# A change to a kernel

A Trainium2 kernel in Tile for eight cores. Each change is traced through the code before it is run; then its result is given, and at the end why.

## The inputs

From the reference program:

~~~python
kernel_name = 'mk_decoder_postln_d1_seqx_r4_c3e902'
~~~

The reference program's inputs, by name, type and shape, before any split over the cores:

~~~text
x: bfloat16 [8, 256, 512]
ctx_2048: bfloat16 [8, 256, 512]
L0_attn_slope_rate: bfloat16 [16, 1, 1]
L0_attn_Wqkv: bfloat16 [6144, 512]
L0_attn_Wg: bfloat16 [2048, 512]
L0_attn_norm_w: bfloat16 [2048]
L0_attn_Wo: bfloat16 [512, 2048]
L0_xattn_time_decay: bfloat16 [512]
L0_xattn_time_first: bfloat16 [512]
L0_ffn_w_fc: bfloat16 [2048, 512]
L0_ffn_w_proj: bfloat16 [512, 2048]
~~~

## The kernel

This version passes the check below. Parts that the changes do not touch are left out, as marked.

~~~python
import concourse.bass as bass
from concourse import mybir
from concourse.libnrt import PhysicalAddress, get_dma_mask_from_physical, logical_to_physical_core_id
BF = mybir.dt.bfloat16
F32 = mybir.dt.float32
ALU = mybir.AluOpType
ACT = mybir.ActivationFunctionType
AX = mybir.AxisListType.X
ET = mybir.EngineType
# ... lines 10 to 23 stand in the diff
        "L0_attn_Wo": (None, ALL),
        "L0_ffn_w_fc": (ALL, None),
        "L0_ffn_w_proj": (None, ALL),
    }
def flat(ap):
    return ap.rearrange("p a b -> p (a b)")
class Group:
    def __init__(self, tag, shape, dt, closers):
        self.tags = tag if isinstance(tag, tuple) else (tag,)
        self.tag, self.shape, self.dt, self.closers = None, shape, dt, closers
        self.end = 0.0
        self.t = None
class Op:
    __slots__ = ("eng", "dur", "fn", "deps", "rel", "tab", "open", "close", "prio", "start", "end", "lat", "idx", "bias", "npred", "succ", "ready", "stage")
class Planner:
    def __init__(self, bufs):
        self.ops, self.lastw, self.readers, self.bufs, self.stage = [], {}, {}, bufs, ""
    def op(self, eng, dur, fn=None, r=(), w=(), rel=0.0, tab=None, open=None, close=None, lat=0.15, after=(), bias=0.0):
        o = Op()
        o.eng, o.dur, o.fn, o.rel, o.tab, o.open, o.close, o.lat = eng, dur, fn, rel, tab, open, close, lat
        deps = set(after)
        for k in r:
            if k in self.lastw:
                deps.add(self.lastw[k])
            self.readers.setdefault(k, []).append(o)
        for k in w:
            deps.update(self.readers.pop(k, ()))
            if k in self.lastw:
                deps.add(self.lastw[k])
            self.lastw[k] = o
        deps.discard(o)
        o.deps, o.idx, o.start, o.bias, o.stage = deps, len(self.ops), None, bias, self.stage
        self.ops.append(o)
        return o
    def plan(self, bias, switch_cost=1.3, slack=0.05):
# ... lines 59 to 67 left out
        free, atab, opened = {}, None, {}
# ... lines 69 to 73 left out
        while left:
            best = None
            for e, l in avail.items():
# ... lines 77 to 80 left out
                for o in l:
                    t, tag = o.ready, None
                    if o.open is not None:
                        tb = None
                        for tg in o.open.tags:
                            gs = opened.setdefault(tg, [])
# ... lines 87 to 122 left out
            if o.close is not None:
                o.close.closers -= 1
                o.close.end = max(o.close.end, o.end + 0.1)
# ... lines 126 to 129 left out
                q.ready = max(q.ready, o.end + o.lat)
                if q.npred == 0:
                    avail.setdefault(q.eng, []).append(q)
            out.append(o)
        out.sort(key=lambda o: (o.start, o.idx))
        return out
def kernel(tc, ins, outs):
    nc = tc.nc
    out = outs[0]
    pe, dve, act, pool, sp = nc.tensor, nc.vector, nc.scalar, nc.gpsimd, nc.sync
# ... lines 140 to 146 stand in the diff
    identf = T([128, 128], F32, "identf")
    ones = T([128, 1], BF, "ones")
# ... lines 149 to 165 stand in the diff
    ginv = T([128, 2], F32, "ginv")
    rampB = T([4, 4, 128], F32, "rampB")
    w4 = T([4, 128], F32, "w4")
    tdw = T([128, 4], F32, "tdw")
# ... lines 170 to 176 stand in the diff
    x1 = [T([128, 512], F32, f"x1{i}") for i in range(2)]
    P = [T([128, 4, 129], F32, f"P{i}") for i in range(2)]
    d0 = T([128, 512], F32, "d0")
    m1 = T([128, 512], F32, "m1")
    m0 = T([128, 512], F32, "m0")
    d2 = T([128, 512], F32, "d2")
    EB = T([128, 2, 4, 129], BF, "EB")
    EV = T([128, 4, 129], BF, "EV")
    EY = T([128, 4, 128], BF, "EY")
    EQ = T([128, 2, 512], BF, "EQ")
    AB = [T([128, 2, 4, 129], BF, f"AB{i}") for i in range(2)]
    den = T([128, 4, 128], BF, "den")
# ... lines 189 to 227 stand in the diff
        if g.t is None:
            g.t = ps.tile(g.shape, g.dt, name="ps_" + g.tag, tag=g.tag, bufs=BUFS[g.tag])
        return g.t
    def c_ident():
        pool.memset(ident[:], 1.0)
        pool.affine_select(out=ident[:], in_=ident[:], compare_op=ALU.is_equal, fill=0.0, base=0,
                           pattern=[[1, 128]], channel_multiplier=-1)
    def c_idx():
        pool.iota(idx[:, 0:128], pattern=[[1, 128]], base=128, channel_multiplier=-1,
                  allow_small_or_imprecise_dtypes=True)
        pool.iota(idx[:, 128:256], pattern=[[1, 128]], base=0, channel_multiplier=-1,
                  allow_small_or_imprecise_dtypes=True)
    def c_tri():
        pool.memset(tri, 1.0)
        pool.affine_select(out=tri, in_=tri, compare_op=ALU.is_ge, fill=0.0, base=0,
# ... lines 243 to 252 left out
    def c_dve():
        dve.memset(ones[:], 1.0)
        dve.memset(sqs[:], 0.0)
        dve.memset(onesf, 1.0)
        dve.memset(nhalf[:], -0.5)
        dve.memset(pmc[:, 0:1], CLIP)
        dve.memset(pmc[:, 1:2], -CLIP)
    op("G", 0.4, c_ident, w=["ident"], rel=1.3)
    op("G", 0.4, c_idx, w=["d2"], rel=1.3)
    op("G", 0.4, c_identf, w=["identf"], rel=1.3)
    op("G", 0.4, c_tri, w=["sq0"], rel=1.3)
    op("G", 0.5, c_ramp, w=["ramp"], rel=1.3)
    op("V", 0.5, c_dve, w=["ones", "m1", "nhalf", "pmc", "sqs"])
    op("V", 0.14, lambda: dve.tensor_scalar(idx[:, 128:256], idx[:, 128:256], 0.0, None, ALU.max), r=["d2"], w=["d2"])
    def c_mem0():
        pool.memset(P[0][:, :, 0:1], NEG)
        pool.memset(EB[:, :, :, 0:1], 0.0)
        pool.memset(EV[:, :, 0:1], 0.0)
    def load(eng, fn, t, w, key, rel=0.5):
        isp = eng is sp
        op("SP" if isp else "A", 0.38 if isp else 0.1, fn, w=[key + "_i"] + list(w) + (["sp_order"] if isp else []),
           rel=rel if isp else 0.95, lat=0.0)
        op("X", 0.9, None, r=[key + "_i"], w=[key + "_x"], lat=0.0)
        op("DMA", t, None, r=[key + "_x"], w=list(w) + [key + "_d"], lat=0.7)
    def ld(eng, t, w, key, o, i):
        def f():
            with nc.allow_non_contiguous_dma(reason="small parameter vectors"):
# ... lines 280 to 290 stand in the diff
        op("X", 0.0, lambda: cc.wait_inc(cc.sems[i], 16, acquire=[dst]), r=["dma" + name], w=["ev" + name])
    def prep_rows(raw, key, on_act=False):
        g = group("w", [128, 512], BF)
        def f():
            t = opened(g)
            for c in range(4):
                pe.transpose(t[:, c * 128 : (c + 1) * 128], raw[:, c * 128 : (c + 1) * 128], ident[:])
        op("P", 0.3, f, r=[key, "ident"], w=[key + "t"], open=g)
        if on_act:
# ... lines 300 to 317 stand in the diff
            t = opened(g)
            for e in range(2):
                for b in range(4):
                    pe.transpose(t[:, e * 512 + b * 128 : e * 512 + (b + 1) * 128], raw4[:, b, e * 128 : (e + 1) * 128], ident[:])
        def cp():
            for e in range(2):
                dve.tensor_scalar(rawf[:, e * 512 : (e + 1) * 512], g.t[:, e * 512 : (e + 1) * 512],
                                  nw[:, e : e + 1], None, ALU.mult)
        op("P", 0.6, f, r=key + ["ident"], w=[key[0] + "t"], open=g)
        if scaled:
            op("V", 0.8, cp, r=[key[0] + "t", "nw"], w=key, close=g)
# ... lines 329 to 389 stand in the diff
       r=["evgam", "m1"], w=["gg"], open=gg)
    def f_gam():
        dve.tensor_reduce(gsc[:], gg.t[:].rearrange("p a b -> p b a"), AX, ALU.add)
        dve.tensor_scalar(gsc[:], gsc[:], 1.0 / (2048 * 512), None, ALU.mult)
        dve.tensor_scalar(ginv[:], gsc[:], 1e-6, None, ALU.add)
        dve.reciprocal(ginv[:], ginv[:])
    op("V", 0.8, f_gam, r=["gg"], w=["gsc", "ginv"], close=gg)
    for j, (keys, parts) in enumerate(((("fcr0", "fcr1"), [fcraw[:, 0, :], fcraw[:, 1, :]]),
                                       (("pjr", "pjr"), [pjraw[:, 0:512], pjraw[:, 512:1024]]))):
        for k, raw in zip(keys, parts):
            def f_tern(raw=raw, j=j):
                dve.tensor_scalar(m0[:], raw, ginv[:, j : j + 1], 1.0, ALU.mult, ALU.min)
                dve.tensor_scalar(m0[:], m0[:], -1.0, MAGIC, ALU.max, ALU.add)
                dve.tensor_scalar(raw, m0[:], MAGIC, None, ALU.subtract)
# ... lines 404 to 418 stand in the diff
    op("V", 0.2, f_td, r=["tdw", "tub"], w=["tdw128", "cwu"])
    op("G", 0.5, c_mem0, w=["P0c", "EBc", "EVc"], rel=6.0)
    def chunk(n, t, j):
        pl.stage = f"c{n}{t}"
# ... lines 423 to 456 stand in the diff
            for a2 in range(2 if t else 1):
                nh = 2 if t else 4
                g = group("s", [128, nh, t + 1, 128])
                si = nsd[0] % 3
                nsd[0] += 1
                h0 = hh + 2 * a2
                sd = sdb[si][:].rearrange("p (a n m) -> p a n m", a=nh, n=t + 1)
                def f_s(g=g, h0=h0, nh=nh):
                    s = opened(g)
                    for a in range(nh):
# ... lines 467 to 517 stand in the diff
        op("V", 0.6, lambda: dve.bn_stats(st1[t][:], X[:]), r=[f"x1{t}"], w=[f"st1{t}"])
        def f_mv():
            dve.bn_aggr(mv1[t][:], st1[t][:])
            dve.tensor_scalar(rs1[t][:], mv1[t][:, 1:2], 1e-5, None, ALU.add)
        op("V", 0.3, f_mv, r=[f"st1{t}"], w=[f"mv1{t}", f"rs1{t}"])
        op("G", 0.5, lambda: pool.tensor_tensor(rs1[t][:], rs1[t][:], nhalf[:, 0:1], ALU.pow), r=[f"rs1{t}"], w=[f"rs1{t}"])
        op("V", 0.46, lambda: dve.tensor_scalar(X[:], X[:], mv1[t][:, 0:1], rs1[t][:], ALU.subtract, ALU.mult),
           r=[f"rs1{t}", f"mv1{t}"], w=[f"x1{t}"])
    def wkv(t):
        pl.stage = f"wkv{t}"
        X = x1[t]
        gk = group("k", [128, 4, 128])
        gu = group("u", [128, 512], closers=2)
        Pt, ABt = P[t], AB[t]
        prev = Pt[:, :, 0:128]
        vs = vT[:, :, t * 128 : (t + 1) * 128]
# ... lines 534 to 543 left out
            op("G", 0.2, lambda: pool.tensor_tensor(Pt[:, :, 0:1], P[0][:, :, 128:129], tdw128[:].unsqueeze(2), ALU.add),
               r=["P0", "P0_0", "P0_1", "P0_2", "tdw128"], w=["P1c"])
# ... lines 546 to 550 left out
            op("V", 0.38, lambda c=c: dve.tensor_tensor_scan(Pt[:, c, 1:129], zero_bc, gk.t[:, c, :], Pt[:, c, 0:1], ALU.add, ALU.max),
               r=[f"kp{t}", f"P{t}c", "zero"], w=[f"P{t}"] if c == 3 else [f"P{t}_{c}"])
        op("V", 0.6, lambda: dve.tensor_tensor(f4(d0[:]), prev, gk.t[:], ALU.subtract),
           r=[f"P{t}", f"P{t}_0", f"P{t}_1", f"P{t}_2", f"P{t}c", f"kp{t}"], w=["d0"], close=gk)
# ... lines 555 to 559 left out
            op("V", 0.34, lambda: dve.tensor_scalar(m1[:], d0[:], -1.0, 0.0, ALU.mult, ALU.min), r=["d0"], w=["m1"])
            op("V", 0.34, lambda: dve.tensor_scalar(m0[:], d0[:], 0.0, None, ALU.min), r=["d0"], w=["m0"])
        op("G", 1.2, lambda: pool.tensor_tensor(f4(d2[:]), f4(d0[:]), cwu[:].unsqueeze(2).to_broadcast([128, 4, 128]), ALU.add),
           r=["d0", "cwu"], w=["d2"])
# ... lines 564 to 569 left out
        op("V", 0.34, lambda: dve.tensor_tensor(EV[:, :, 1:129], EB[:, 1, :, 1:129], vs, ALU.mult), r=["EB1", "vT"], w=["EV"])
        op("G", 1.1, lambda: pool.tensor_tensor(f4(EQ[:, 0, :]), f4(EQ[:, 1, :]), vs, ALU.mult), r=["EQ1", "vT"], w=["EQ0"])
        op("V", 1.12, lambda: dve.tensor_tensor_scan(flat(ABt[:, 1]), flat(EB[:, 0]), flat(EB[:, 1]), 0.0, ALU.mult, ALU.add),
           r=["EB0", "EB1", "EBc"], w=[f"AB1{t}"])
        op("V", 1.12, lambda: dve.tensor_tensor_scan(flat(ABt[:, 0]), flat(EB[:, 0]), flat(EV[:]), 0.0, ALU.mult, ALU.add),
           r=["EB0", "EV", "EBc", "EVc"], w=[f"AB0{t}"])
        op("V", 0.34, lambda: dve.tensor_tensor(den[:], EY[:], ABt[:, 1, :, 0:128], ALU.mult), r=["EY", f"AB1{t}"], w=["den"])
        op("V", 0.34, lambda: dve.tensor_tensor(den[:], den[:], f4(EQ[:, 1, :]), ALU.add), r=["EQ1"], w=["den"])
        op("A", 0.52, lambda: act.activation(d0[:], flat(den[:]), ACT.Ln), r=["den"], w=["d0"], tab="nle", lat=0.25)
        op("A", 0.52, lambda: act.activation(flat(den[:]), d0[:], ACT.Exp, scale=-1.0), r=["d0"], w=["den"], tab="nle", lat=0.25)
        op("V", 0.34, lambda: dve.tensor_tensor(EY[:], EY[:], ABt[:, 0, :, 0:128], ALU.mult), r=[f"AB0{t}"], w=["EY"])
        op("V", 0.34, lambda: dve.tensor_tensor(EY[:], EY[:], f4(EQ[:, 0, :]), ALU.add), r=["EQ0"], w=["EY"])
        op("V", 0.34, lambda: dve.tensor_tensor(EY[:], EY[:], den[:], ALU.mult), r=["den"], w=["EY"])
        def f_y():
            for c in range(4):
                pe.matmul(gu.t[:, c * 128 : (c + 1) * 128], lhsT=EY[:, c, :], rhs=ident[:], start=False, stop=(c == 3))
        op("P", 0.27, f_y, r=["EY", "ident"], w=[f"u{t}"])
        return gu
# ... lines 588 to 616 stand in the diff
            for b in range(4):
                pe.matmul(p[:, b * 128 : (b + 1) * 128], lhsT=la["sw4"][:, b : b + 1].to_broadcast([128, 128]), rhs=identf[:],
                          start=True, stop=True)
        op("P", 1.05, f, r=["sw4", "identf"], w=["swp"], open=g)
        op("A", 0.5, lambda: act.activation(la["swb"][:], g.t[:], ACT.Copy, scale=-1.0), r=["swp"], w=["swb"], close=g)
    def ln2(t, gu):
# ... lines 623 to 629 stand in the diff
        def f_ve():
            dve.tensor_scalar(S(2), S(1), 1e-5, None, ALU.add)
            dve.tensor_scalar(S(3), S(1), 1.0 + 1e-6, 1e-11, ALU.mult, ALU.add)
        op("V", 0.14, f_ve, r=[K("mv")], w=[K("ve")])
        op("G", 0.66, lambda: pool.tensor_tensor(S(2, 4), S(2, 4), nhalf[:], ALU.pow), w=[K("ve")])
        op("V", 0.46, lambda: dve.tensor_scalar(la["junk"][:], la["xb", t][:], 0.0, None, ALU.add, ALU.min, accum_out=S(7)),
           r=[K("xb")], w=[K("mn"), "junk"])
        op("V", 0.2, lambda: dve.tensor_reduce(S(8), S(6, 8), AX, ALU.max, apply_absolute_value=True), r=[K("mx"), K("mn")], w=[K("gam")])
        op("V", 0.2, lambda: dve.tensor_scalar(S(9, 11), pmc[:], S(8), None, ALU.mult), r=[K("gam"), "pmc"], w=[K("hl")])
        op("V", 0.33, lambda: dve.tensor_scalar(la["xb", t][:], la["xb", t][:], S(9), S(10), ALU.min, ALU.max), r=[K("hl")], w=[K("xb")])
        g = group("w", [128, 512], BF)
        def f():
            p = opened(g)
            for c in range(4):
                pe.transpose(p[:, c * 128 : (c + 1) * 128], la["xb", t][:, c * 128 : (c + 1) * 128], ident[:])
        op("P", 0.27, f, r=[K("xb")], w=[K("xp")], open=g)
        op("V", 0.33, lambda: dve.tensor_copy(la["x2T", t][:], g.t[:]), r=[K("xp")], w=[K("x2T")], close=g)
# ... lines 647 to 653 left out
    def ffn(t):
        pl.stage = f"fc{t}"
        S = lambda a, b=None: la["sm", t][:, a : (b or a + 1)]
        K = lambda n: f"{n}_{t}"
        H = lambda q: la["h", t][:, q * 512 : (q + 1) * 512]
        sth = lambda: la["sth", t]
        ext = lambda: la["ext", t]
# ... lines 661 to 663 left out
            def f(g=g, e=e, rg=rg):
                p = opened(g)
                for c in range(4):
                    pe.matmul(p[:], lhsT=la["x2T", t][:, c * 128 : (c + 1) * 128],
                              rhs=ev_fc[:, 4 * rg : 4 * rg + 4, e * 512 + c * 128 : e * 512 + (c + 1) * 128],
                              start=(c == 0), stop=(c == 3))
# ... lines 670 to 672 left out
            op("V", 0.34, lambda q=q: dve.tensor_scalar(la["junk"][:], H(q), 0.0, None, ALU.add, ALU.max, accum_out=ext()[:, 0, q : q + 1]),
               r=[K(f"h{q}")], w=[K(f"ex{q}"), "junk"], lat=0.05)
            op("V", 0.34, lambda q=q: dve.tensor_scalar(la["junk"][:], H(q), 0.0, None, ALU.add, ALU.min, accum_out=ext()[:, 1, q : q + 1]),
               r=[K(f"h{q}")], w=[K(f"en{q}"), "junk"], lat=0.05)
# ... lines 677 to 681 left out
        pl.stage = f"pj{t}"
# ... lines 683 to 689 left out
        for q in range(4):
            op("V", 0.33, lambda q=q: dve.tensor_scalar(H(q), H(q), S(13), S(14), ALU.min, ALU.max), r=[K("hh")], w=[K(f"h{q}")])
            g = group("w", [128, 512], BF)
            def f(g=g, q=q):
                p = opened(g)
                for c in range(4):
                    pe.transpose(p[:, c * 128 : (c + 1) * 128], H(q)[:, c * 128 : (c + 1) * 128], ident[:])
            op("P", 0.27, f, r=[K(f"h{q}")], w=[K(f"tp{q}")], open=g)
            hT = lambda q=q: flat(la["hT", t][:, 4 * q : 4 * q + 4, :])
            if q % 2 == 0 and t:
                op("V", 0.33, lambda g=g, hT=hT: dve.tensor_copy(hT(), g.t[:]), r=[K(f"tp{q}")], w=[K(f"hT{q}")], close=g)
# ... lines 701 to 703 left out
            def f(q=q):
                p = opened(ga)
                for k in range(4 * q, 4 * q + 4):
                    e, r = k // 8, k % 8
                    pe.matmul(p[:], lhsT=la["hT", t][:, k, :], rhs=ev_pj[:, r, e * 512 : (e + 1) * 512], start=(k == 0), stop=(k == 15))
            op("P", 1.05, f, r=[K(f"hT{q}"), "evpj"], w=[K("pj")], open=ga if q == 0 else None)
        def f_rh():
# ... lines 711 to 713 left out
            pool.tensor_tensor(S(16), S(16), nhalf[:, 0:1], ALU.pow)
            pool.tensor_tensor(S(16), S(16), gsc[:, 1:2], ALU.mult)
            pool.tensor_tensor(S(17), S(11), S(16), ALU.mult)
        op("V", 0.1, lambda: dve.tensor_reduce(S(16), sth()[:, 1, :], AX, ALU.add), r=[K(f"hq{q}") for q in range(4)], w=[K("rh")])
        op("G", 1.5, f_rh, r=[K("mh")], w=[K("rh")])
        op("V", 0.66, lambda: dve.scalar_tensor_tensor(la["x2", t][:], la["swb"][:], S(17), la["x2", t][:], ALU.mult, ALU.add),
           r=[K("rh"), "swb"], w=[K("x2")])
        u3 = lambda: la["u3", t][:]
        op("V", 0.66, lambda: dve.scalar_tensor_tensor(u3(), ga.t[:], S(16), la["x2", t][:], ALU.mult, ALU.add),
           r=[K("pj"), K("x2"), K("rh")], w=[K("u3")], close=ga)
        op("V", 0.6, lambda: dve.bn_stats(la["st", t][:, 6:12], u3()), r=[K("u3")], w=[K("st3")])
        def f_mv():
            dve.bn_aggr(S(18, 20), la["st", t][:, 6:12])
            dve.tensor_scalar(S(20), S(19), 1e-5, None, ALU.add)
        op("V", 0.3, f_mv, r=[K("st3")], w=[K("mv3")])
        op("G", 0.5, lambda: pool.tensor_tensor(S(20), S(20), nhalf[:, 0:1], ALU.pow), w=[K("mv3")])
        op("V", 0.46, lambda: dve.tensor_scalar(la["osb", t][:], u3(), S(18), S(20), ALU.subtract, ALU.mult), r=[K("mv3"), K("u3")], w=[K("osb")])
# ... lines 731 to 761 stand in the diff
    ln2(1, gu1)
    ffn(1)
    plan = pl.plan(BIAS)
    warm, end = {}, 0.0
    s_ops = [o for o in plan if o.open is not None and o.open.tag == "s"]
    for o in plan:
        if o.eng == "P":
            if o.start < s_ops[0].start:
                warm[o.idx] = max(0, int((o.start - max(end, 3.6)) * 0.9 / 0.43))
            elif end > s_ops[-1].end + 1.0:
                warm[o.idx] = int((o.start - end) * WARM / 0.26)
            end = o.end
    with tc.manual_schedule(engines={ET.PE, ET.DVE, ET.Activation, ET.SP, ET.Pool}):
        tab = None
        for o in plan:
            if o.eng == "A" and o.tab and o.tab != tab:
                tab = o.tab
                act.preload_act_table_set(TABLES[tab])
            if o.eng == "P":
                for _ in range(warm.get(o.idx, 0)):
                    t = ps.tile([128, 512], F32, name="ps_warm", tag="s", bufs=BUFS["s"])
                    pe.matmul(t[:], lhsT=ident[:], rhs=sqs[:], start=True, stop=True)
# ... lines 784 to 790 stand in the diff
~~~

## The check

Each version is built for the chip and then run in the instruction-level simulator with its race detector on. The run must end, and the outputs must be finite and agree with the reference within bounds. A version can fail by a data race, a semaphore race, a deadlock, NaN or inf, wrong values, a read of memory that it has not written, or a refusal by the build. The simulator fills memory that was never written with NaN and refuses most reads of bytes that still belong to an earlier tile. Tile gives a tile its slot at its first write; tiles of one tag take their slots in the order in which the code first writes them, while other ready work may be reordered; a deadlock over slots is found when the kernel is built.

## Change 1, to the kernel above

~~~diff
--- before.py
+++ after.py
@@ -10,14 +10,14 @@
 ALL = ("core_a", "core_b", "hbm")
 NEG = -1e38
 WARM = 0.6
-BIAS = {'cq11': -1.9, 'wkv1': 0.7, 'ck10': 6.6, 'cv01': -27.3, 'attn0': 11.4, 'cq00': 0.1, 'fc0': -1.1, 'cg10': 15.7, 'cv11': 1.1, 'cg01': -2.4, 'cv10': 2.1, 'ln20': 17.6, 'cq10': -7.9, 'ck01': 7.7, 'cq01': 14.4, 'wop': -6.7, 'ck00': 0.6, 'wo0': 8.1, 'wo1': -0.9, 'cg11': 1.6}
+BIAS = {}
 MAGIC = 12582912.0
 CLIP = (128.0 - 1e-6) / 128.0
 TABLES = {"nle": "natural_log_exp_and_others", "silu": "silu_and_others", "gelu": "gelu_and_others"}
 def input_shard_spec():
     return {
-        "x": (ALL, None, None),
         "ctx_2048": (ALL, None, None),
+        "L0_attn_slope_rate": (ALL, None, None),
         "L0_attn_Wqkv": (ALL, None),
         "L0_attn_Wg": (ALL, None),
         "L0_attn_norm_w": (ALL,),
@@ -140,7 +140,6 @@
     groups = [list(range(8))]
     keep = tc.alloc_tile_pool(name="keep", bufs=1, side="left")
     ps = tc.alloc_tile_pool(name="ps", bufs=1, space=bass.MemoryType.PSUM)
-    fr = tc.alloc_tile_pool(name="fr", bufs=1, side="right")
     def T(shape, dt, name, p=keep):
         return p.tile(shape, dt, name=name)
     ident = T([128, 128], BF, "ident")
@@ -149,17 +148,17 @@
     nhalf = T([128, 2], F32, "nhalf")
     pmc = T([128, 2], F32, "pmc")
     xt = T([128, 2, 512], BF, "xt")
-    xT = T([128, 4, 256], BF, "xT")
+    xT = T([128, 4, 2, 8, 128], BF, "xT")
     vT = T([128, 4, 256], BF, "vT")
     qT = T([128, 16, 256], BF, "qT")
     kT = T([128, 16, 256], BF, "kT")
     vv = T([128, 2, 16, 128], BF, "vv")
-    GT = T([128, 2, 16, 128], BF, "GT")
-    ev_g = [T([128, 8, 512], BF, f"evg{i}") for i in range(2)]
+    pay = [[T([128, 8, 130], BF, f"pay{t}{e}") for e in range(2)] for t in range(2)]
+    rec = [T([128, 2, 8, 130], BF, f"rec{t}") for t in range(2)]
     ev_wo = T([128, 8, 1024], BF, "evwo")
     ev_fc = T([128, 8, 1024], BF, "evfc")
     ev_pj = T([128, 8, 1028], BF, "evpj")
-    D = T([128, 16, 2, 128], BF, "D")
+    D = T([128, 2, 2, 128], BF, "D")
     gam_all = T([128, 8, 2], F32, "gam_all")
     gam_mine = T([128, 2], F32, "gam_mine")
     gsc = T([128, 2], F32, "gsc")
@@ -170,7 +169,6 @@
     tdw128 = T([128, 4], F32, "tdw128")
     cwu = T([128, 4], F32, "cwu")
     sq = [T([128, 512], BF, f"sq{i}") for i in range(2)]
-    sqa = T([128, 512], F32, "sqa")
     sqs = T([128, 512], BF, "sqs")
     sdb = [T([128, 512], BF, f"sd{i}") for i in range(3)]
     rm = [T([128, 1], F32, f"rm{i}") for i in range(2)]
@@ -189,39 +187,51 @@
     st1 = [T([128, 6], F32, f"st1{i}") for i in range(2)]
     mv1 = [T([128, 2], F32, f"mv1{i}") for i in range(2)]
     rs1 = [T([128, 1], F32, f"rs1{i}") for i in range(2)]
-    ev_qkv = [T([128, 8, 512], BF, f"evf{i}", fr) for i in range(6)]
-    wr = [T([128, 2, 512], BF, f"wr{i}", fr) for i in range(3)]
-    fcraw = T([128, 2, 512], BF, "fcraw", fr)
-    pjraw = T([128, 1028], BF, "pjraw", fr)
-    nwb = T([128, 2], BF, "nwb", fr)
-    nw = T([128, 2], F32, "nw", fr)
-    slb = T([128, 16], BF, "slb", fr)
-    nsl = T([128, 16], F32, "nsl", fr)
-    tdb = T([128, 4], BF, "tdb", fr)
-    td4 = T([4, 128], BF, "td4", fr)
-    tub = T([128, 4], BF, "tub", fr)
+    la = {}
+    for t in range(2):
+        for nm, shape, dt in (("osb", [128, 512], BF), ("ov", [128, 7, 512], BF), ("xb", [128, 512], BF),
+                              ("x2T", [128, 512], BF), ("x2", [128, 512], F32), ("h", [128, 2048], BF),
+                              ("hT", [128, 16, 128], BF), ("u3", [128, 512], F32), ("sth", [128, 2, 4], F32),
+                              ("ext", [128, 2, 4], F32), ("sm", [128, 24], F32), ("st", [128, 12], F32)):
+            la[nm, t] = T(shape, dt, f"{nm}{t}")
+    for nm, shape, dt in (("junk", [128, 512], BF), ("junka", [128, 512], BF), ("sw4", [128, 4], F32), ("swb", [128, 512], F32)):
+        la[nm] = T(shape, dt, nm)
+    fcraw = T([128, 2, 512], BF, "fcraw")
+    pjraw = T([128, 1028], BF, "pjraw")
+    nwb = T([128, 2], BF, "nwb")
+    nw = T([128, 2], F32, "nw")
+    slb = T([128, 2], BF, "slb")
+    nsl = T([128, 2], F32, "nsl")
+    tdb = T([128, 4], BF, "tdb")
+    td4 = T([4, 128], BF, "td4")
+    tub = T([128, 4], BF, "tub")
+    as_bf = lambda t: t[:].bitcast(BF)
+    halves = lambda a: [a[:, 0:512], a[:, 512:1024]]
+    hT1 = flat(la["hT", 1][:])
+    wraw = [hT1[:, i * 512 : (i + 1) * 512] for i in range(4)] + halves(as_bf(la["x2", 1])) + halves(as_bf(la["u3", 1]))
+    woraw, ctxraw = as_bf(la["x2", 0]), as_bf(la["u3", 0])
+    xraw = [[la["h", 0][:, 0:1024], la["h", 0][:, 1024:2048], flat(la["hT", 0][:])[:, 0:1024], flat(la["hT", 0][:])[:, 1024:2048]],
+            [la["h", 1][:, 0:1024], la["h", 1][:, 1024:2048], as_bf(x1[0]), as_bf(x1[1])]]
+    xkey = [[["h0_0", "h1_0"], ["h2_0", "h3_0"], ["hT0_0", "hT1_0"], ["hT2_0", "hT3_0"]],
+            [["h0_1", "h1_1"], ["h2_1", "h3_1"], ["x10"], ["x11"]]]
     tri = sq[0][:, 0:128]
     idx = d2
     onesf = m1[:, 0:128]
     pj4 = pjraw[:, 0:1024].rearrange("p (b c) -> p b c", b=4)
-    wo4 = flat(wr[0][:]).rearrange("p (b c) -> p b c", b=4)
-    ctx = wr[2]
+    wo4 = woraw.rearrange("p (b c) -> p b c", b=4)
     wq, wg = ins["L0_attn_Wqkv"], ins["L0_attn_Wg"]
-    pieces = [("q0", wq, 0, wr[0][:, 0, :]), ("k0", wq, 1, wr[0][:, 1, :]), ("v0", wq, 2, wr[1][:, 0, :]),
-              ("g0", wg, 0, wr[1][:, 1, :]), ("q1", wq, 3, wr[2][:, 0, :]), ("k1", wq, 4, wr[2][:, 1, :]),
-              ("v1", wq, 5, wr[1][:, 0, :]), ("g1", wg, 1, wr[1][:, 1, :])]
-    rawkey = {"q0": "wr00", "k0": "wr01", "v0": "wr10", "g0": "wr11", "q1": "wr20", "k1": "wr21", "v1": "wr10", "g1": "wr11"}
-    ev = dict(q0=ev_qkv[0], k0=ev_qkv[1], v0=ev_qkv[2], q1=ev_qkv[3], k1=ev_qkv[4], v1=ev_qkv[5], g0=ev_g[0], g1=ev_g[1])
+    pieces = [("q0", wq, 0), ("k0", wq, 1), ("v0", wq, 2), ("g0", wg, 0),
+              ("q1", wq, 3), ("k1", wq, 4), ("v1", wq, 5), ("g1", wg, 1)]
+    W = {p[0]: wraw[i] for i, p in enumerate(pieces)}
     cc_cm = tc.collective(
         replica_groups=groups,
-        shared_outs=[e[:] for e in ev_qkv + ev_g + [ev_wo, ev_fc, ev_pj]] + [gam_all[:]],
-        sems=12,
+        shared_outs=[e[:] for e in [ev_wo, ev_fc, ev_pj] + rec + [la["ov", t] for t in range(2)]] + [gam_all[:]],
+        sems=10,
     )
     cc = cc_cm.__enter__()
     BUFS = {"w": 3, "s": 2, "k": 1, "u": 1, "a": 1}
     pl = Planner(BUFS)
     op = pl.op
-    la = {}
     def group(tag, shape, dt=F32, closers=1):
         return Group(tag, shape, dt, closers)
     def opened(g):
@@ -280,11 +290,15 @@
                 eng.dma_start(out=o, in_=i)
         return load(eng, f, t, w, key)
     def ldw(i):
-        n, src, b, raw = pieces[i]
-        ld(sp, 0.4, [rawkey[n]], n, raw, src[b * 128 : (b + 1) * 128, :])
+        n, src, b = pieces[i]
+        ld(sp, 0.4, ["W" + n], n, W[n], src[b * 128 : (b + 1) * 128, :])
+    def ldx(t, i):
+        ld(act, 0.75, xkey[t][i], f"xr{t}{i}", xraw[t][i].rearrange("p (b c) -> p b c", b=2),
+           ins["x"][2 * i : 2 * i + 2, t * 128 : (t + 1) * 128, :].rearrange("b p c -> p b c"))
     lanes = []
-    def send(name, i, dst, src, keys, t):
-        o = op("G", 0.08, lambda: cc.remote_dma_broadcast_einops(dst, src, remote_sem=cc.sems[i], repeat="R p f -> S p R f"),
+    def send(name, i, dst, src, keys, t, **how):
+        how = how or {"repeat": "R p f -> S p R f"}
+        o = op("G", 0.08, lambda: cc.remote_dma_broadcast_einops(dst, src, remote_sem=cc.sems[i], **how),
                r=keys, w=["snd" + name], lat=0.5, after=[lanes[-4]] if len(lanes) >= 4 else [])
         x = op("DMA", t, None, r=["snd" + name] + keys, w=["dma" + name], lat=0.5)
         lanes.append(x)
@@ -300,18 +314,28 @@
             op("A", 0.48, lambda: act.activation(raw, g.t[:], ACT.Copy), r=[key + "t"], w=[key], close=g)
         else:
             op("V", 0.33, lambda: dve.tensor_copy(raw, g.t[:]), r=[key + "t"], w=[key], close=g)
-    def prep_x(src, key, dst, dkey, on_act=False):
+    def prep_ctx():
         g = group("w", [128, 4, 256], BF)
+        src = ctxraw.rearrange("p (t c) -> p t c", t=2)
         def f():
             t = opened(g)
             for c in range(4):
                 for tt in range(2):
                     pe.transpose(t[:, c, tt * 128 : (tt + 1) * 128], src[:, tt, c * 128 : (c + 1) * 128], ident[:])
-        op("P", 0.6, f, r=[key, "ident"], w=[key + "t"], open=g)
-        if on_act:
-            op("A", 0.75, lambda: act.activation(dst[:], g.t[:], ACT.Copy), r=[key + "t"], w=[dkey], close=g)
+        op("P", 0.6, f, r=["u3_0", "ident"], w=["ctxt"], open=g)
+        op("A", 0.75, lambda: act.activation(vT[:], g.t[:], ACT.Copy), r=["ctxt"], w=["vT"], close=g)
+    def prep_x(t, i):
+        g = group(("w", "a", "u", "k"), [128, 4, 2, 128], BF)
+        def f():
+            p = opened(g)
+            for c in range(4):
+                for b in range(2):
+                    pe.transpose(p[:, c, b, :], xraw[t][i][:, b * 512 + c * 128 : b * 512 + (c + 1) * 128], ident[:])
+        op("P", 0.55, f, r=xkey[t][i] + ["ident"], w=[f"xt{t}{i}"], open=g)
+        if i % 2:
+            op("A", 0.9, lambda: act.activation(xT[:, :, t, 2 * i : 2 * i + 2, :], g.t[:], ACT.Copy), r=[f"xt{t}{i}"], w=[f"xT{t}{i}"], close=g)
         else:
-            op("V", 0.6, lambda: dve.tensor_copy(dst[:], g.t[:]), r=[key + "t"], w=[dkey], close=g)
+            op("V", 0.6, lambda: dve.tensor_copy(xT[:, :, t, 2 * i : 2 * i + 2, :], g.t[:]), r=[f"xt{t}{i}"], w=[f"xT{t}{i}"], close=g)
     def prep_cols(raw4, rawf, key, scaled):
         g = group("w", [128, 1024], BF)
         def f():
@@ -329,61 +353,63 @@
         else:
             op("A", 0.75, lambda: act.activation(rawf, g.t[:], ACT.Copy), r=[key[0] + "t"], w=key, close=g)
     ldw(0)
-    ld(act, 0.8, ["xt"], "x", xt[:], ins["x"][0].rearrange("(t p) c -> p t c", p=128))
-    ld(sp, 0.1, ["slb"], "slb", slb[:], ins["L0_attn_slope_rate"].rearrange("h a b -> (a b) h").to_broadcast([128, 16]))
+    ldx(0, 0)
+    ldx(0, 1)
     ldw(1)
+    ldw(2)
+    ldw(3)
+    ldx(0, 2)
+    ldx(0, 3)
+    ld(sp, 0.1, ["slb"], "slb", slb[:], ins["L0_attn_slope_rate"].rearrange("h a b -> (a b) h").to_broadcast([128, 2]))
     ld(sp, 0.1, ["tdb"], "tdb", tdb[:], ins["L0_xattn_time_decay"].rearrange("(c p) -> p c", p=128))
     ld(sp, 0.05, ["td4"], "td4", td4[:], ins["L0_xattn_time_decay"].rearrange("(c p) -> c p", p=128))
-    ldw(2)
-    prep_rows(pieces[0][3], "wr00")
-    def prep_send(i):
-        n, _, _, raw = pieces[i]
-        send(n, i, ev[n][:], raw, [rawkey[n]], 2.95)
-    prep_send(0)
-    op("V", 0.08, lambda: dve.tensor_scalar(nsl[:], slb[:], -1.0, None, ALU.mult), r=["slb"], w=["nsl"])
-    prep_x(xt, "xt", xT, "xT")
-    ld(sp, 0.1, ["nwb"], "nw", nwb[:], ins["L0_attn_norm_w"].rearrange("(e p) -> p e", p=128))
-    ld(sp, 0.2, ["tub"], "tu", tub[:], ins["L0_xattn_time_first"].rearrange("(c p) -> p c", p=128))
-    ldw(3)
     ldw(4)
     ldw(5)
+    ldw(6)
+    ldw(7)
+    ld(sp, 0.1, ["nwb"], "nw", nwb[:], ins["L0_attn_norm_w"].rearrange("(e p) -> p e", p=128))
+    ld(sp, 0.8, ["x2_0"], "wo", wo4, ins["L0_attn_Wo"].rearrange("(b p) c -> p b c", p=128))
     ld(sp, 0.8, ["fcr0", "fcr1"], "fc", fcraw[:], ins["L0_ffn_w_fc"].rearrange("(e p) c -> p e c", p=128))
     ld(sp, 0.8, ["pjr"], "pj", pj4, ins["L0_ffn_w_proj"].rearrange("(b p) c -> p b c", p=128))
-    for i in range(1, 6):
-        prep_rows(pieces[i][3], rawkey[pieces[i][0]])
-        prep_send(i)
+    for i in range(4):
+        ldx(1, i)
+    ld(sp, 0.2, ["tub"], "tu", tub[:], ins["L0_xattn_time_first"].rearrange("(c p) -> p c", p=128))
+    ld(sp, 0.8, ["u3_0"], "ctx", ctxraw.rearrange("p (t c) -> p t c", t=2), ins["ctx_2048"][0].rearrange("(t p) c -> p t c", p=128))
+    def f_own():
+        pid = sp.partition_id()
+        sp.dma_start(out=xt[:], in_=ins["x"][bass.ds(pid, 1), :, :].rearrange("o (t p) c -> p (o t) c", p=128))
+    load(sp, f_own, 0.8, ["xt"], "x")
+    for i, (n, _, _) in enumerate(pieces):
+        prep_rows(W[n], "W" + n)
+        if i == 0:
+            prep_x(0, 0)
+            prep_x(0, 1)
+        elif i == 3:
+            prep_x(0, 2)
+            prep_x(0, 3)
+    for i in range(4):
+        prep_x(1, i)
+    op("V", 0.08, lambda: dve.tensor_scalar(nsl[:], slb[:], -1.0, None, ALU.mult), r=["slb"], w=["nsl"])
     op("A", 0.1, lambda: act.activation(tdw[:], tdb[:], ACT.Exp), r=["tdb"], w=["tdw", "texp"], tab="nle")
     op("A", 0.2, lambda: act.activation(w4[:], td4[:], ACT.Exp), r=["td4"], w=["w4", "texp"], tab="nle")
-    for e, (tmp, tkeys) in enumerate(((GT, [f"g0{t}{j}" for t in range(2) for j in range(2)]),
-                                      (vv, [f"v0{t}{j}" for t in range(2) for j in range(2)]))):
-        arg = tmp[:].rearrange("p t h m -> p (t h m)").bitcast(F32).rearrange("p (h c) -> p h c", h=8)
-        for r in range(8):
-            op("V", 0.26, lambda r=r, e=e, arg=arg: dve.tensor_scalar(arg[:, r, :], idx[:, 0:256], nsl[:, 2 * r + e : 2 * r + e + 1], None, ALU.mult),
-               r=["d2", "nsl"], w=[f"Da{e}{r}"])
-        op("A", 1.2, lambda e=e, arg=arg: act.activation(D[:, 8 * e : 8 * e + 8, :, :].rearrange("p h k m -> p h (k m)"), arg, ACT.Exp),
-           r=[f"Da{e}{r}" for r in range(8)] + ["texp"], w=[f"Dr{e}"] + tkeys, tab="nle")
     for e in range(2):
-        op("V", 0.6, lambda e=e: dve.tensor_tensor(D[:, 8 * e : 8 * e + 8, 1, :], D[:, 8 * e : 8 * e + 8, 1, :],
-                                                   tri.unsqueeze(1).to_broadcast([128, 8, 128]), ALU.mult),
-           r=[f"Dr{e}", "sq0"], w=[f"D{e}"])
+        op("V", 0.26, lambda e=e: dve.tensor_scalar(d0[:, 256 * e : 256 * e + 256], idx[:, 0:256], nsl[:, e : e + 1], None, ALU.mult),
+           r=["d2", "nsl"], w=[f"Da{e}", "d0"])
+    op("A", 0.5, lambda: act.activation(D[:].rearrange("p h k m -> p (h k m)"), d0[:], ACT.Exp),
+       r=["Da0", "Da1", "d0", "texp"], w=["Dr"], tab="nle")
+    op("V", 0.2, lambda: dve.tensor_tensor(D[:, :, 1, :], D[:, :, 1, :], tri.unsqueeze(1).to_broadcast([128, 2, 128]), ALU.mult),
+       r=["Dr", "sq0"], w=["D"])
     pl.stage = "gam"
     op("V", 1.14, lambda: dve.tensor_reduce(gam_mine[:, 0:1], flat(fcraw[:]), AX, ALU.add, apply_absolute_value=True),
        r=["fcr0", "fcr1"], w=["gm"])
     op("V", 1.14, lambda: dve.tensor_reduce(gam_mine[:, 1:2], pjraw[:, 0:1024], AX, ALU.add, apply_absolute_value=True),
        r=["pjr"], w=["gm"])
-    send("gam", 8, gam_all[:], gam_mine[:], ["gm"], 0.1)
+    send("gam", 4, gam_all[:], gam_mine[:], ["gm"], 0.1)
     pl.stage = ""
-    ld(sp, 0.8, ["wr00", "wr01"], "wo", wo4, ins["L0_attn_Wo"].rearrange("(b p) c -> p b c", p=128))
-    ldw(6)
-    ldw(7)
-    for i in (6, 7):
-        prep_rows(pieces[i][3], rawkey[pieces[i][0]])
-        prep_send(i)
     pl.stage = "wop"
     op("V", 0.07, lambda: dve.tensor_scalar(nw[:], nwb[:], 0.5, None, ALU.mult), r=["nwb"], w=["nw"])
-    prep_cols(wo4, flat(wr[0][:]), ["wr00", "wr01"], True)
-    send("wo", 9, ev_wo[:], flat(wr[0][:]), ["wr00", "wr01"], 5.9)
-    ld(sp, 0.8, ["wr20", "wr21"], "ctx", ctx[:], ins["ctx_2048"][0].rearrange("(t p) c -> p t c", p=128))
+    prep_cols(wo4, woraw, ["x2_0"], True)
+    send("wo", 5, ev_wo[:], woraw, ["x2_0"], 5.9)
     pl.stage = "tern"
     gg = group("w", [128, 8, 2])
     op("P", 0.2, lambda: pe.matmul(flat(opened(gg)[:]), lhsT=onesf, rhs=flat(gam_all[:]), start=True, stop=True),
@@ -404,15 +430,15 @@
             op("V", 1.2, f_tern, r=["ginv"], w=[k, "m0"])
     for e in range(2):
         prep_rows(fcraw[:, e, :], f"fcr{e}", True)
-    send("fc", 10, ev_fc[:], flat(fcraw[:]), ["fcr0", "fcr1"], 5.9)
+    send("fc", 6, ev_fc[:], flat(fcraw[:]), ["fcr0", "fcr1"], 5.9)
     def f_rows():
         with nc.allow_low_precision("sums of at most 256 ternary values are exact in bf16"):
             dve.tensor_reduce(pjraw[:, 1024:1028], pj4, AX, ALU.add)
     op("V", 1.14, f_rows, r=["pjr"], w=["pjs"])
     prep_cols(pj4, pjraw[:, 0:1024], ["pjr"], False)
-    send("pj", 11, ev_pj[:], pjraw[:], ["pjr", "pjs"], 5.9)
+    send("pj", 7, ev_pj[:], pjraw[:], ["pjr", "pjs"], 5.9)
     pl.stage = "ctx"
-    prep_x(ctx, "wr20", vT, "vT", True)
+    prep_ctx()
     def f_td():
         dve.tensor_scalar(tdw128[:], tdw[:], -128.0, None, ALU.mult)
         dve.tensor_tensor(cwu[:], tdw[:], tub[:], ALU.subtract)
@@ -423,34 +449,35 @@
         kind, e = n[0], int(n[1])
         ts = slice(t * 128, (t + 1) * 128)
         hh = e * 8 + 4 * j
-        g = group(("w", "a", "u", "k") if e == 0 else "w", [128, 4, 128])
-        src = ev[n]
+        g = group(("w", "a", "u", "k") if t == 0 else "w", [128, 4, 128])
+        wt = W[n]
         def f():
             p = opened(g)
             if kind == "v":
-                for c in range(4):
-                    pe.matmul(p[:], lhsT=xT[:, c, ts], rhs=src[:, 4 * j : 4 * j + 4, c * 128 : (c + 1) * 128],
-                              start=(c == 0), stop=(c == 3))
-            else:
                 for a in range(4):
                     for c in range(4):
-                        pe.matmul(p[:, a, :], lhsT=src[:, 4 * j + a, c * 128 : (c + 1) * 128],
-                                  rhs=xT[:, c, ts], start=(c == 0), stop=(c == 3))
+                        pe.matmul(p[:, a, :], lhsT=xT[:, c, t, 4 * j + a, :], rhs=wt[:, c * 128 : (c + 1) * 128],
+                                  start=(c == 0), stop=(c == 3))
+            else:
+                for c in range(4):
+                    pe.matmul(p[:], lhsT=wt[:, c * 128 : (c + 1) * 128], rhs=xT[:, c, t, 4 * j : 4 * j + 4, :],
+                              start=(c == 0), stop=(c == 3))
         def ev_f():
             p = g.t
             if kind == "g":
-                act.activation(GT[:, t, hh : hh + 4, :], p[:], ACT.Tanh, scale=0.5)
+                act.activation(pay[t][e][:, 4 * j : 4 * j + 4, 0:128], p[:], ACT.Tanh, scale=0.5)
             else:
                 dst = {"q": qT[:, hh : hh + 4, ts], "k": kT[:, hh : hh + 4, ts], "v": vv[:, t, hh : hh + 4, :]}[kind]
                 act.activation(dst, p[:], ACT.Silu)
-        op("P", 1.05, f, r=["ev" + n, "xT"], w=[f"pc{n}{t}{j}"], open=g)
+        op("P", 1.05, f, r=["W" + n, f"xT{t}{2 * j}", f"xT{t}{2 * j + 1}"], w=[f"pc{n}{t}{j}"], open=g)
         op("A", 0.5, ev_f, r=[f"pc{n}{t}{j}"], w=[f"{n}{t}{j}"], close=g, tab="silu")
     nsd = [0]
-    def attn(t):
-        pl.stage = f"attn{t}"
+    def attn(t, e):
+        pl.stage = f"attn{t}{e}"
         ts = slice(t * 128, (t + 1) * 128)
-        for c4 in range(4):
-            e, j = c4 // 2, c4 % 2
+        gss = group("w", [128, 8], closers=1)
+        P_ = pay[t][e]
+        for j in range(2):
             hh = e * 8 + 4 * j
             go = group("w", [128, 4, 128], closers=2)
             qk = [f"g{e}{t}{j}", f"q{e}{t}{j}"] + [f"k{e}{n}{j}" for n in range(t + 1)]
@@ -467,51 +494,53 @@
                         for n in range(t + 1):
                             pe.matmul(s[:, a, n, :], lhsT=kT[:, h0 + a, n * 128 : (n + 1) * 128], rhs=qT[:, h0 + a, ts],
                                       start=True, stop=True)
-                def f_d(g=g, h0=h0, nh=nh, sd=sd):
-                    dh = D[:, h0 : h0 + nh, :, :] if t else D[:, h0 : h0 + nh, 1:2, :]
-                    dve.tensor_tensor(sd, g.t[:], dh, ALU.mult)
+                def f_d(g=g, nh=nh, sd=sd):
+                    if t:
+                        dve.tensor_tensor(sd, g.t[:], D[:, e].unsqueeze(1).to_broadcast([128, nh, 2, 128]), ALU.mult)
+                    else:
+                        dve.tensor_tensor(sd[:, :, 0, :], g.t[:, :, 0, :], D[:, e, 1:2, :].to_broadcast([128, nh, 128]), ALU.mult)
                 def f_av(h0=h0, nh=nh, sd=sd, a2=a2, go=go):
                     o = opened(go)
                     for a in range(nh):
                         for n in range(t + 1):
                             pe.matmul(o[:, 2 * a2 + a, :], lhsT=vv[:, n, h0 + a, :], rhs=sd[:, a, n, :],
                                       start=(n == 0), stop=(n == t))
-                key = f"{t}{c4}{a2}"
+                key = f"{t}{e}{j}{a2}"
                 op("P", 0.27, f_s, r=qk, w=["s" + key, "s_order"], open=g)
-                op("V", 0.6, f_d, r=["s" + key, f"D{e}"], w=[f"sd{si}"], close=g)
-                op("P", 0.27, f_av, r=[f"sd{si}"] + [f"v{e}{n}{j}" for n in range(t + 1)], w=[f"o{t}{c4}"],
+                op("V", 0.6, f_d, r=["s" + key, "D"], w=[f"sd{si}"], close=g)
+                op("P", 0.27, f_av, r=[f"sd{si}"] + [f"v{e}{n}{j}" for n in range(t + 1)], w=[f"o{t}{e}{j}"],
                    open=go if a2 == 0 else None)
-            s2 = c4 % 2
-            op("A", 0.48, lambda go=go, s2=s2: act.activation(sq[s2][:], flat(go.t[:]), ACT.Square),
-               r=[f"o{t}{c4}"], w=[f"sq{s2}"], close=go)
-            gs = GT[:, t, hh : hh + 4, :]
-            op("V", 0.6, lambda go=go, gs=gs: dve.scalar_tensor_tensor(flat(gs), flat(gs), 1.0, flat(go.t[:]), ALU.add, ALU.mult),
-               r=[f"o{t}{c4}", f"g{e}{t}{j}"], w=[f"G{t}{c4}"], close=go)
-            if c4 == 1:
-                op("G", 1.15, lambda: pool.tensor_tensor(sqa[:], sq[0][:], sq[1][:], ALU.add), r=["sq0", "sq1"], w=["sqa"])
-            elif c4 == 2:
-                op("G", 1.2, lambda: pool.tensor_tensor(sqa[:], sqa[:], sq[0][:], ALU.add), r=["sq0", "sqa"], w=["sqa"])
-            elif c4 == 3:
-                op("G", 1.2, lambda: pool.tensor_tensor(sqs[:], sqa[:], sq[1][:], ALU.add), r=["sq1", "sqa"], w=["sqs"])
-        g = group("w", [128, 1])
-        def f_ss():
-            p = opened(g)
-            for a in range(4):
-                pe.matmul(p[:], lhsT=sqs[:, a * 128 : (a + 1) * 128], rhs=ones[:], start=(a == 0), stop=(a == 3))
-        op("P", 0.3, f_ss, r=["sqs", "ones"], w=[f"ss{t}"], open=g)
-        op("V", 0.07, lambda: dve.tensor_scalar(rm[t][:], g.t[:], 1.0 / 2048, 1.1920929e-07, ALU.mult, ALU.add),
-           r=[f"ss{t}"], w=[f"rm{t}"], close=g)
-        op("G", 0.5, lambda: pool.tensor_tensor(rm[t][:], rm[t][:], nhalf[:, 0:1], ALU.pow), r=[f"rm{t}", "nhalf"], w=[f"rm{t}"])
+            op("A", 0.48, lambda go=go, j=j: act.activation(sq[j][:], flat(go.t[:]), ACT.Square),
+               r=[f"o{t}{e}{j}"], w=[f"sq{j}"], close=go)
+            gs = P_[:, 4 * j : 4 * j + 4, 0:128]
+            op("V", 0.6, lambda go=go, gs=gs: dve.scalar_tensor_tensor(gs, gs, 1.0, go.t[:], ALU.add, ALU.mult),
+               r=[f"o{t}{e}{j}", f"g{e}{t}{j}"], w=[f"pay{t}{e}{j}"], close=go)
+            def f_ss(j=j):
+                p = opened(gss)
+                for a in range(4):
+                    pe.matmul(p[:, 4 * j + a : 4 * j + a + 1], lhsT=sq[j][:, a * 128 : (a + 1) * 128], rhs=ones[:], start=True, stop=True)
+            op("P", 0.3, f_ss, r=[f"sq{j}", "ones"], w=[f"ss{t}{e}"], open=gss if j == 0 else None)
+        def f_pays():
+            dve.tensor_copy(P_[:, :, 128], gss.t[:])
+            dve.tensor_tensor(P_[:, :, 129], gss.t[:], P_[:, :, 128], ALU.subtract)
+        op("V", 0.15, f_pays, r=[f"ss{t}{e}"], w=[f"pays{t}{e}"], close=gss)
+        send(f"a{t}{e}", 2 * t + e, rec[t][:, e], P_[:], [f"pay{t}{e}0", f"pay{t}{e}1", f"pays{t}{e}"], 1.6, rearrange="R p S f -> S p R f")
     def wo_ln1(t):
         pl.stage = f"wo{t}"
+        def f_rm():
+            v = rec[t][:].rearrange("p e r f -> p (e r) f")[:, :, 128:130]
+            dve.tensor_reduce(rm[t][:], v, mybir.AxisListType.XY, ALU.add)
+            dve.tensor_scalar(rm[t][:], rm[t][:], 1.0 / 2048, 1.1920929e-07, ALU.mult, ALU.add)
+        op("V", 0.15, f_rm, r=[f"eva{t}0", f"eva{t}1"], w=[f"rm{t}"])
+        op("G", 0.5, lambda: pool.tensor_tensor(rm[t][:], rm[t][:], nhalf[:, 0:1], ALU.pow), r=["nhalf"], w=[f"rm{t}"])
         g = group("a", [128, 512])
         for c4 in range(4):
             def f(c4=c4):
                 p = opened(g)
                 for h in range(4 * c4, 4 * c4 + 4):
                     e, r = h // 8, h % 8
-                    pe.matmul(p[:], lhsT=GT[:, t, h, :], rhs=ev_wo[:, r, e * 512 : (e + 1) * 512], start=(h == 0), stop=(h == 15))
-            op("P", 1.05, f, r=["evwo", f"G{t}{c4}"], w=[f"wo{t}"], open=g if c4 == 0 else None)
+                    pe.matmul(p[:], lhsT=rec[t][:, e, r, 0:128], rhs=ev_wo[:, r, e * 512 : (e + 1) * 512], start=(h == 0), stop=(h == 15))
+            op("P", 1.05, f, r=["evwo", f"eva{t}{c4 // 2}"], w=[f"wo{t}"], open=g if c4 == 0 else None)
         X = x1[t]
         op("V", 0.66, lambda: dve.scalar_tensor_tensor(X[:], g.t[:], rm[t][:], xt[:, t, :], ALU.mult, ALU.add),
            r=[f"wo{t}", f"rm{t}", "xt"], w=[f"x1{t}"], close=g)
@@ -588,29 +617,10 @@
     zero = T([128, 1], F32, "zero")
     zero_bc = zero[:].to_broadcast([128, 128])
     op("V", 0.06, lambda: dve.memset(zero[:], 0.0), w=["zero"])
-    cc2 = {}
-    def f_switch():
-        cc_cm.__exit__(None, None, None)
-        fr.release()
-        p = tc.alloc_tile_pool(name="la", bufs=1, side="right", reuse_waits="tile")
-        la["pool"] = p
-        for t in range(2):
-            for nm, shape, dt in (("osb", [128, 512], BF), ("ov", [128, 7, 512], BF), ("xb", [128, 512], BF),
-                                  ("x2T", [128, 512], BF), ("x2", [128, 512], F32), ("h", [128, 2048], BF),
-                                  ("hT", [128, 16, 128], BF), ("u3", [128, 512], F32), ("sth", [128, 2, 4], F32),
-                                  ("ext", [128, 2, 4], F32), ("sm", [128, 24], F32), ("st", [128, 12], F32)):
-                la[nm, t] = p.tile(shape, dt, name=f"{nm}{t}")
-        for nm, shape, dt in (("junk", [128, 512], BF), ("junka", [128, 512], BF), ("sw4", [128, 4], F32), ("swb", [128, 512], F32)):
-            la[nm] = p.tile(shape, dt, name=nm)
-        cm = tc.collective(replica_groups=groups, shared_outs=[la["ov", t][:] for t in range(2)], sems=2)
-        cc2["cm"] = cm
-        cc2["h"] = cm.__enter__()
-    def post_switch():
-        pl.stage = 'sw'
-        op("X", 0.0, f_switch, r=["evgam", "evwo", "evfc", "evpj"],
-           w=[k for k in list(pl.readers) + list(pl.lastw) if k.startswith(("wr", "fcr", "pjr", "pjs", "nwb", "nw", "slb", "nsl", "tdb", "td4", "tub", "evq", "evk", "evv", "evg"))] + ["LA"])
+    def swsums():
+        pl.stage = "sw"
         op("V", 0.1, lambda: dve.tensor_reduce(la["sw4"][:], ev_pj[:, :, 1024:1028].rearrange("p r b -> p b r"), AX, ALU.add),
-           r=["LA", "evpj"], w=["sw4"])
+           r=["evpj"], w=["sw4"])
         g = group("w", [128, 512])
         def f():
             p = opened(g)
@@ -623,7 +633,7 @@
         pl.stage = f"ln2{t}"
         S = lambda a, b=None: la["sm", t][:, a : (b or a + 1)]
         K = lambda n: f"{n}_{t}"
-        op("V", 0.6, lambda: dve.bn_stats(la["st", t][:, 0:6], gu.t[:]), r=["LA", f"u{t}"], w=[K("st")])
+        op("V", 0.6, lambda: dve.bn_stats(la["st", t][:, 0:6], gu.t[:]), r=[f"u{t}"], w=[K("st")])
         op("V", 0.2, lambda: dve.bn_aggr(S(0, 2), la["st", t][:, 0:6]), r=[K("st")], w=[K("mv")])
         op("V", 0.66, lambda: dve.tensor_scalar(la["xb", t][:], gu.t[:], S(0), None, ALU.subtract, ALU.max, accum_out=S(6)),
            r=[K("mv")], w=[K("xb"), K("mx")], close=gu)
@@ -731,31 +741,34 @@
         if t == 0:
             op("G", 0.4, lambda: f_out(0, [ET.Pool]), r=[K("osb")], w=[K("ov")], lat=4.5)
     def f_out(t, engines):
-        h = cc2["h"]
+        h = cc
         rows = lambda u, lo, hi: out[lo:hi, u * 128 : (u + 1) * 128, :].rearrange("b p f -> p b f")
         for arm in tc.SwitchCoreId(engines, n=512):
             rank = arm.logical % 8
             if rank:
                 to = PhysicalAddress.from_phys(logical_to_physical_core_id(arm.logical - rank, arm.node_id_4), node_id=arm.node_id_4)
-                h.remote_dma(la["ov", t][:, rank - 1, :], la["osb", t][:], remote_sem=h.sems[t], pid=to.pnc, routing_id=to.rid,
+                h.remote_dma(la["ov", t][:, rank - 1, :], la["osb", t][:], remote_sem=h.sems[8 + t], pid=to.pnc, routing_id=to.rid,
                              dma_engine_mask=get_dma_mask_from_physical(arm.pa.phys, to.phys))
             elif t == 0:
                 h.wait_entry_barrier(synchronizes=[la["ov", 0][:]])
             else:
                 for u in range(2):
-                    h.wait_inc(h.sems[u], 80, acquire=[la["ov", u][:]])
+                    h.wait_inc(h.sems[8 + u], 80, acquire=[la["ov", u][:]])
                     sp.dma_start(out=rows(u, 0, 1), in_=la["osb", u][:].unsqueeze(1))
                     sp.dma_start(out=rows(u, 1, 8), in_=la["ov", u][:])
-    for n, _, _, _ in pieces:
-        for t in range(2):
+    for t in range(2):
+        for e in range(2):
             for j in range(2):
-                chunk(n, t, j)
-    attn(0)
+                for n in "qkvg":
+                    chunk(n + str(e), t, j)
+    attn(0, 0)
+    attn(0, 1)
+    swsums()
     wo_ln1(0)
     gu0 = wkv(0)
-    attn(1)
+    attn(1, 0)
+    attn(1, 1)
     wo_ln1(1)
-    post_switch()
     ln2(0, gu0)
     gu1 = wkv(1)
     ffn(0)
@@ -784,7 +797,6 @@
             if o.fn is not None:
                 o.fn()
     f_out(1, [ET.Pool, ET.SP])
-    cc2["cm"].__exit__(None, None, None)
-    la["pool"].release()
+    cc_cm.__exit__(None, None, None)
     ps.release()
     keep.release()
~~~

### Trace

1. The diff, hunk by hunk.
- Header: `BIAS = {}`; `x` leaves the shard spec and `L0_attn_slope_rate` enters it.
- Tiles: pool `fr` is gone. `xT` becomes `[128, 4, 2, 8, 128]`, `D` `[128, 2, 2, 128]`. `pay`, `rec` replace `GT`, `ev_g`, `ev_qkv`; `sqa` goes.
- `la` moves into `keep`. Raw weights and x alias late tiles.
- Collective: one instead of two, `sems=10`, with `rec` and `ov` shared.
- Helpers: `ldx`, `send(..., **how)`, `prep_ctx`, `prep_x`, `f_own`.
- D build, semaphore numbers 4 to 7, `chunk`, `attn`, `wo_ln1`, `swsums` instead of `post_switch`, `f_out` on `cc` with sems 8 and 9, call order, teardown.

2. SBUF space, since `la` (45472 + 4112 bytes) no longer overlays `fr`.
- In bytes per partition, `ident` to `xt`: 2834. `xT` 16384, `vT` 2048, `qT`/`kT`/`vv` 24576, running 45842.
- `pay` 4 x 2080 and `rec` 2 x 4160: 62482. `ev_wo`, `ev_fc`, `ev_pj` 49216: 111698.
- `D` to `cwu`: 115418. `sq`, `sqs`, `sdb`, `rm`: 121570. `x1`, `P`, `d0`..`d2`: 137986. `EB` to `den`: 149306. Small statistics: 149378.
- `la` 49584: 198962. `fcraw`, `pjraw`, small vectors, `zero`: 203366.
The Trainium skill's SBUF page gives about 208 KiB, 212992 bytes. About 9.4 KiB remains, and small padding per tile fits. No refusal follows.

3. PSUM: `BUFS` totals 3+2+1+1+1 = 8 banks. `prep_x` opens `[128, 4, 2, 128]` BF, 2048 bytes, exactly one bank. `gss` is `[128, 8]` F32. Fits.

4. Layout of the projections. `prep_rows(W[n], "W" + n)` leaves in-features on partitions and out-features in columns of block c. For q, `lhsT=wt[:, c*128:...]` with `rhs=xT[:, c, t, 4*j:4*j+4, :]` writes 512 columns, [feature, batch, token]. For v, `lhsT=xT[:, c, t, 4*j+a, :]` gives [token, feature] in `p[:, a, :]`. Each `a` finishes its four accumulating steps before the next `start`, so the bit clear over the bank (PSUM page) cannot break an open sum.
The x read: `prep_x(t, i)` fills batches 2i and 2i+1; chunk j reads 4j..4j+3 with keys `xT{t}{2j}` and `xT{t}{2j+1}`. j=1 uses i=2,3. Closed.

5. Are aliased raw buffers overwritten early? `xraw[0]` uses keys `h0_0`..`h3_0` and `hT0_0`..`hT3_0`, the names that `ffn(0)` writes; `xraw[1][2]` uses `x10`, the name in `wo_ln1(0)`. `woraw` uses `x2_0`, `ctxraw` `u3_0`. All but `x10` match `K(...)`. The weights in `hT1`, `x2_1` and `u3_1` carry keys `Wq0` etc., which differ from `hT0_1`. But `ln2(1)` needs `wkv(1)`, which needs `eva10`, `eva11` and the t=0 state `P0`, itself behind `eva00`, `eva01`; those sends come after every chunk. Tile also orders the memory accesses themselves. Closed.

6. Decay. The slope shard is two heads, so `slb` `[128, 2]` and `nsl[:, e:e+1]` match the two slots of `D`. `d0[:, 256*e:256*e+256]` is filled for e=0,1 before the Exp. `act.activation(D[:].rearrange("p h k m -> p (h k m)"), d0[:], ACT.Exp)` pairs `[128, 512]` with `[128, 512]`. Both have 512 elements per partition in the same order, so values agree. Elsewhere ACT and DVE operands are flattened to equal shapes, such as `act.activation(d0[:], flat(den[:]), ACT.Ln)`.

7. Attention at t=0: `sd[:, :, 0, :]` `[128, 4, 128]` times `D[:, e, 1:2, :]` broadcast over four batches. At t=1, nh=2: `D[:, e].unsqueeze(1)` broadcast to `[128, 2, 2, 128]`. Head e of this core serves every batch, so one mask per e is right.
The Square result feeds `pe.matmul(p[:, 4*j+a : ...], start=True, stop=True)`: one-shot columns, each overwritten; later clears touch bits and not data. All eight columns are written before `f_pays`, which needs `ss{t}{e}`. `f_pays` stores a bf16 sum and its bf16 remainder; its subtract has one PSUM input. Closed.

8. Could `gss` starve tag `w`? It opens at `f_ss` j=0, after `go` j=0 is squared. Then j=1 needs one more `w` slot out of three. Three open `gss` would block the tag, while `s_order` keeps the score matmuls in sequence attn00, attn01, attn10. The planner's slot lines are partly left out, so its exact order cannot be formed; no cycle shows.

9. Exchange. `send(f"a{t}{e}", 2*t+e, rec[t][:, e], P_[:], ..., rearrange="R p S f -> S p R f")` covers sems 0 to 3. Source `[128, 8, 130]` is (p, S, f), destination `[128, 8, 130]` is (p, R, f): core S gets its batch from core R. The wait of 16 is the count used for the other sends, and the 8 sources use a symmetric split; the API's internals are not printed. `pay[t][e]` and `rec[t]` have four and two separate tiles, never rewritten after sending. `wo_ln1` reads `rec[t][:, e, r, 0:128]` after `eva{t}{c4 // 2}`, where c4=0,1 is e=0 and c4=2,3 is e=1. `f_rm` waits for both and sums 16 x 2 values over XY to `[128, 1]`, then divides by 2048. Matches `ev_wo[:, r, e*512...]`.

10. Semaphores: 0-3 attention, 4 gam, 5 wo, 6 fc, 7 pj, 8-9 output; ten in all, each with one purpose. The threshold 80 for output is unchanged with the same senders and masks. `wait_entry_barrier` is now asked of a collective already used; `ov` no longer overlays buffers in use, so the second entry barrier that protected it is not needed. Whether a repeated call is harmless lies in the builder.

11. Own rows: `f_own` reads `ins["x"][bass.ds(pid, 1), ...]` on SP; `(o t)` merges since o has size 1. `xt` is `[128, 2, 512]`. The rank order agrees with the old shards if `partition_id` is the rank; output rows by `arm.logical % 8` are consistent with that.

12. Weighing. No certain fault was found. The open risks are a build refusal in step 10 and the rank in step 11, then a slot cycle. The riskiest new access is the read of `rec` in `wo_ln1`, closed by `r=["evwo", f"eva{t}{c4 // 2}"]`. The forecast is a pass, with a build refusal as the next candidate.

Verdict before the run: it passes the check (chance of passing: 64 in 100).

### Result

The version passed the check.

## Why change 1 passed

A near version produced NaN or inf:

~~~text
concourse.bass_interp.WorkerFailure: Worker process crashed during simulation: 1 (exit code 1), 2 (exit code 1), 3 (exit code 1), 4 (exit code 1), 5 (exit code 1), 6 (exit code 1), 7 (exit code 1), 8 (exit code 1)
Worker 1 raised bass_rust.NonfiniteError: pay00_111 has 1 nan elements, 0.006009615384615385%
(The other workers' errors are in this exception's `raised`, and on stderr.)
~~~

From that version to this one:

~~~diff
--- before.py
+++ after.py
@@ -281,5 +281,5 @@
     def load(eng, fn, t, w, key, rel=0.5):
         isp = eng is sp
-        op("SP" if isp else "A", 0.38 if isp else 0.1, fn, w=[key + "_i"] + list(w) + (["sp_order"] if isp else ["act_order"]),
+        op("SP" if isp else "A", 0.38 if isp else 0.1, fn, w=[key + "_i"] + list(w) + (["sp_order"] if isp else []),
            rel=rel if isp else 0.95, lat=0.0)
         op("X", 0.9, None, r=[key + "_i"], w=[key + "_x"], lat=0.0)
@@ -521,12 +521,14 @@
                     pe.matmul(p[:, 4 * j + a : 4 * j + a + 1], lhsT=sq[j][:, a * 128 : (a + 1) * 128], rhs=ones[:], start=True, stop=True)
             op("P", 0.3, f_ss, r=[f"sq{j}", "ones"], w=[f"ss{t}{e}"], open=gss if j == 0 else None)
-        op("V", 0.1, lambda: dve.tensor_copy(P_[:].rearrange("p b f -> p (b f)").bitcast(F32).rearrange("p (b f) -> p b f", b=8)[:, :, 64], gss.t[:]),
-           r=[f"ss{t}{e}"], w=[f"pays{t}{e}"], close=gss)
+        def f_pays():
+            dve.tensor_copy(P_[:, :, 128], gss.t[:])
+            dve.tensor_tensor(P_[:, :, 129], gss.t[:], P_[:, :, 128], ALU.subtract)
+        op("V", 0.15, f_pays, r=[f"ss{t}{e}"], w=[f"pays{t}{e}"], close=gss)
         send(f"a{t}{e}", 2 * t + e, rec[t][:, e], P_[:], [f"pay{t}{e}0", f"pay{t}{e}1", f"pays{t}{e}"], 1.6, rearrange="R p S f -> S p R f")
     def wo_ln1(t):
         pl.stage = f"wo{t}"
         def f_rm():
-            v = rec[t][:].rearrange("p e r f -> p (e r f)").bitcast(F32).rearrange("p (s f) -> p s f", f=65)
-            dve.tensor_reduce(rm[t][:], v[:, :, 64], AX, ALU.add)
+            v = rec[t][:].rearrange("p e r f -> p (e r) f")[:, :, 128:130]
+            dve.tensor_reduce(rm[t][:], v, mybir.AxisListType.XY, ALU.add)
             dve.tensor_scalar(rm[t][:], rm[t][:], 1.0 / 2048, 1.1920929e-07, ALU.mult, ALU.add)
         op("V", 0.15, f_rm, r=[f"eva{t}0", f"eva{t}1"], w=[f"rm{t}"])
~~~

The place where this rewrite could most easily break is the fp32 sum of squares that must travel inside the bf16 tile `pay[t][e]`. `f_pays` keeps it right: `dve.tensor_copy(P_[:, :, 128], gss.t[:])` rounds the sum to bf16, and the subtract puts the remainder in column 129. Both are real bf16 numbers, and finite when the sum is. `f_rm` adds all 16 x 2 of them with `mybir.AxisListType.XY`.

The near version bitcast the payload to F32 and stored the raw sum at word 64, which is bf16 columns 128 and 129. The low half of an fp32 word is arbitrary mantissa bits; read as bf16, an all-ones exponent with a nonzero fraction is a NaN. The message agrees: 1 NaN in `pay00_111`, and 0.006009615384615385% is 1 of 16640, which is 128 x 130, one batch slice of the payload. Likely the check fell on a slice being sent.

The rule is that where the simulator tests an operand for NaN, it goes by the dtype of the view through which it is read, and the send reads `P_[:]` with no bitcast, as bf16. The near version's F32 view read the words back whole, and both ends are bf16, so the chip would likely move the same bytes unharmed; not run. The other differing line only drops `act_order`, a planner ordering key, and does not explain a NaN.

The trace in hindsight. The forecast was right. Step 7 decided it in part: "stores a bf16 sum and its bf16 remainder" names the safe form, but the trace never asked whether the payload's bits are finite as bf16, the risk the near version shows. The sums recount: 203366 bytes used, about 9,400 left of about 208 KiB; 8 PSUM banks; ten semaphores.

The result settles, for the simulator, step 10's doubt about `wait_entry_barrier` on the used collective and step 11's about `partition_id`. Step 8 rested on left-out planner lines, and step 9's count of 16 on unprinted internals; the run met no slot cycle and no race there.

To carry over. When an fp32 value is packed into a bf16 tile that is sent to other cores through a bf16 view, check that each half is a finite bf16 number: a bitcast can leave a NaN pattern in the low half, while a bf16 sum plus a bf16 remainder does not.
